# A change to a kernel

A Trainium2 kernel in Tile for eight cores. Each change is traced through the code before it is run; then its result is given, and at the end why.

## The inputs

From the reference program:

~~~python
kernel_name = 'mk_audio_tower_d1_tok_audfeat256_r4_b3420e'
~~~

The reference program's inputs, by name, type and shape, before any split over the cores:

~~~text
x: bfloat16 [64, 256, 128]
L0_tok_filt: bfloat16 [8, 128]
L0_tok_W_k: bfloat16 [1024, 64]
L0_tok_b_k: bfloat16 [64]
L0_attn_x_mix: bfloat16 [6, 64]
L0_attn_W_r: bfloat16 [64, 64]
L0_attn_W_k: bfloat16 [64, 64]
L0_attn_W_v: bfloat16 [64, 64]
L0_attn_W_o: bfloat16 [64, 64]
L0_attn_A_w: bfloat16 [64, 64]
L0_attn_B_w: bfloat16 [64, 64]
L0_attn_b_w: bfloat16 [64]
L0_attn_A_a: bfloat16 [64, 64]
L0_attn_B_a: bfloat16 [64, 64]
L0_attn_b_a: bfloat16 [64]
L0_attn_A_g: bfloat16 [64, 128]
L0_attn_B_g: bfloat16 [128, 64]
L0_attn_k_k: bfloat16 [64]
L0_attn_k_a: bfloat16 [64]
L0_attn_r_k: bfloat16 [64]
L0_attn_gn_w: bfloat16 [64]
L0_attn_gn_b: bfloat16 [64]
L0_ffn_gamma: bfloat16 [64]
L0_ffn_beta: bfloat16 [64]
L0_ffn_Wr: bfloat16 [64, 8]
L0_ffn_br: bfloat16 [8]
L0_ffn_W1: bfloat16 [8, 64, 128]
L0_ffn_b1: bfloat16 [8, 128]
L0_ffn_W2: bfloat16 [8, 128, 64]
L0_ffn_b2: bfloat16 [8, 64]
~~~

## The kernel

This version passes the check below. Parts that the changes do not touch are left out, as marked.

~~~python
import numpy as np
import ml_dtypes
import concourse.bass as bass
from concourse import mybir
F32 = mybir.dt.float32
F16 = mybir.dt.float16
BF16 = mybir.dt.bfloat16
I32 = mybir.dt.int32
U16 = mybir.dt.uint16
ACT = mybir.ActivationFunctionType
OP = mybir.AluOpType
DECAY_SCALE = -0.6065306597126334
KSH = 56.0 * float(np.log(2.0))
NLEV = 7
def _bc(ap, dim, n):
    shape = list(ap.shape)
    shape[dim] = n
    return ap.broadcast_to(shape)
def input_shard_spec():
    return {"x": (("core_a", "core_b", "hbm"), None, None)}
def _consts():
    i = np.arange(128)
    ident = np.eye(128)
    half = (i[:, None] // 64) == (i[None, :] // 64)
    cblk = np.eye(128) - half / 64.0
    tri = (i[:, None] <= i[None, :]) * 1.0
# ... lines 27 to 32 left out
    cdup = np.tile(c64, (2, 2))
    idup = np.tile(np.eye(64), (2, 2))
    d8 = (i[:, None] // 8 == np.arange(8)[None, :]) * 1.0
    pack = np.concatenate([ident, cblk, tri, ones, blk, cdup, idup, avg2, d8], axis=1).astype(np.float16)
    strict = (i[:, None] < i[None, :]) * 1
    incl = (i[:, None] <= i[None, :]) * 1
    maskA = np.concatenate([strict, incl, strict, incl], axis=1).astype(np.uint16)
    lev = []
    for n in range(NLEV):
        s = 1 << n
        j = np.array([c for c in range(128) if (c // s) % 2 == 0])
        m = ((i[:, None] // (2 * s)) == (j[None, :] // (2 * s))) & ((i[:, None] // s) % 2 == 1)
        lev.append(m.astype(np.uint16))
    masks = np.concatenate([maskA] + lev, axis=1)
    return pack, masks
def kernel(tc, ins, outs):
    nc = tc.nc
    out = outs[0]
    pack, masks = _consts()
    c_pack = nc.inline_tensor(pack, name="cpack")
    c_id = nc.inline_tensor(np.eye(128).astype(ml_dtypes.bfloat16), name="cid")
    c_mask = nc.inline_tensor(masks, name="cmask")
    A = lambda n: ins["L0_attn_" + n]
    Fn = lambda n: ins["L0_ffn_" + n]
    x = ins["x"]
    SHARE = {"he0": ("big", 2), "he1": ("big", 2)}
    for a, b in (("og", "t1"), ("sqo", "sqk"), ("sqh", "sqk"), ("h2s", "asb"), ("yg", "tw"), ("repa", "rep"),
                 ("repo", "rep"), ("reph", "rep"), ("gt6", "gt"), ("gt7", "gt"), ("svb", "gt"), ("sq", "sqk"), ("repk", "sgt")):
        SHARE[a] = (b, 1)
    for j in range(8):
        SHARE[f"zs{j // 4}{j % 4}"] = ("zs", 3)
    for j, a in enumerate(("Vt", "ksb", "kf", "gsb")):
        SHARE[f"zq{j}"] = (a, 1)
    with tc.sbuf_pool(name="const", bufs=1) as cp, tc.sbuf_pool(name="work", bufs=1) as work, tc.psum_pool(
        name="ps0", bufs=3
    ) as pp0, tc.psum_pool(name="ps1", bufs=3) as pp1, tc.psum_pool(name="ps2", bufs=2) as pp2:
        pools = [pp0, pp1, pp2]
        def psq(q, shape, dt=F32):
            return pools[q].tile(shape, dt, name=f"ps{q}", tag=f"ps{q}")
        def ctile(shape, dt, name):
            return cp.tile(shape, dt, name=name)
        xtok = [ctile([128, 2, 4, 128], BF16, f"xtok{q}") for q in range(2)]
        def xload(q, eng):
            for hh in range(2):
                eng.dma_start(
                    out=xtok[q][:, hh], in_=x[4 * hh + 2 * q : 4 * hh + 2 * q + 2, :, :].flatten().rearrange("(p f) -> p f", p=128)
                )
        identb = ctile([128, 128], BF16, "identb")
# ... lines 81 to 83 left out
        NBIG = 7
        ident, cblk, tri, ones128, blkc, cdup, idup = (cpk[:, 128 * k : 128 * k + 128] for k in range(NBIG))
# ... lines 86 to 91 left out
        mk = ctile([128, 512 + 64 * NLEV], U16, "mk")
# ... lines 93 to 109 left out
        NA = 9
# ... lines 111 to 117 left out
        VN = [A("b_a"), A("k_k"), A("k_a"), A("r_k"), A("gn_w"), A("gn_b"), Fn("gamma"), Fn("beta")]
        NV = len(VN)
# ... lines 120 to 122 left out
        V_BA, V_KK, V_KA, V_RK, V_GW, V_GB, V_GAM, V_BET = range(NV)
        bwrow = ctile([128, 128], BF16, "bwrow")
# ... lines 125 to 133 left out
        Asb = [work.tile([128, 4, 8, 128], F16, name=f"Asb{q}", tag=f"big_{q}", bufs=2) for q in range(2)]
        Esb = [[[ctile([128, 4, 128], F16, f"Esb{q}{hh}_{n}") for n in range(NLEV)] for hh in range(2)] for q in range(2)]
        XX = [[ctile([128, 1152], F16, f"XX{q}{hh}") for hh in range(2)] for q in range(2)]
        S0 = [ctile([128, 2, 128], BF16, f"S0{q}") for q in range(2)]
        E2 = [ctile([128, 4, 130], BF16, f"E2{q}") for q in range(2)]
        hs = [ctile([128, 2, 258], F16, f"hs{q}") for q in range(2)]
        hcp = [ctile([128, 512], F16, f"hcp{q}") for q in range(2)]
        xnb = [ctile([128, 512], F16, f"xn{q}") for q in range(2)]
        ygs_ = [ctile([128, 512], F16, f"ygs{q}") for q in range(2)]
        c2 = lambda t: t[:, 0:496].rearrange("p (a b) -> p a b", a=2)
        ysb = [[ctile([128, 4, 64], BF16, f"ysb{q}{hh}") for hh in range(2)] for q in range(2)]
        wbd = ctile([128, 2, 8, 128], F16, "wbd")
        bd = ctile([128, 5, 128], F16, "bd")
        kc = ctile([128, 2], F32, "kc")
        nc.vector.memset(xT[0][:, :, 512:520], 0.0)
        nc.vector.memset(xT[1][:, :, 512:520], 0.0)
        nc.vector.memset(kc[:, 0:1], KSH)
        nc.vector.memset(kc[:, 1:2], -KSH)
        for q in range(2):
            nc.vector.memset(hs[q][:, :, 0:1], 0.0)
        act0 = ctile([128, 1], F32, "act0")
        nc.scalar.activation(act0[:], kc[:, 0:1], ACT.Tanh)
        nc.vector.memset(wbd[:], 0.0)
        nc.vector.memset(bd[:], 0.0)
        id8 = work.tile([128, 512], F16, name="id8", tag="ygb_1", bufs=1)
        v8 = lambda t: t.rearrange("p (k i) -> p k i", i=128)
        def fill(q, hh):
            eng = nc.vector if q == 0 else nc.gpsimd
            if hh == 0 and q == 0:
                nc.vector.tensor_copy(v8(id8[:]), _bc(identb[:].unsqueeze(1), 1, 4))
            for w in range(2):
                eng.tensor_copy(XX[q][hh][:, 512 * w : 512 * w + 512], id8[:])
            if q == 1:
                for m in range(1, 4):
                    nc.gpsimd.memset(Asb[1][:, m, 4 * hh : 4 * hh + 4], 0.0)
            for n in range(NLEV):
                eng.tensor_copy(Esb[q][hh][n][:], v8(id8[:]))
        filtT = ctile([128, 8], BF16, "filtT")
        wc = ctile([128, 8, 64], F16, "wc")
        def xtrans(q):
            for hh in range(2):
                tp = psq(q, [128, 4, 128], BF16)
                for j in range(4):
                    nc.tensor.transpose(tp[:, j], xtok[q][:, hh, j], identb[:])
                dst = xT[q][:, hh, 0:512].rearrange("d (p j) -> d j p", j=4)
                if hh == 0:
                    nc.vector.tensor_copy(dst, tp[:])
                else:
                    nc.scalar.copy(dst, tp[:])
        def wtq(q, shape, dt, name):
            tag, n = SHARE.get(name, (name, 1))
            return work.tile(shape, dt, name=f"{name}_{q}", tag=f"{tag}_{q}", bufs=n)
        reps = {}
        def rs_stats(q, sq, nm):
            st = psq(q, [128, 4, 2])
            for c in range(4):
                nc.tensor.matmul(st[:, c], lhsT=sq[:, 128 * c : 128 * c + 128], rhs=avg2[:], start=True, stop=True)
            return st
        def rs_steps(q, st, scale, eps, op, nm, wide=False):
            xx = wtq(q, [128, 8], F32, "nx" + nm)
            yy = wtq(q, [128, 8], F32, "ny" + nm)
            tt = wtq(q, [128, 8], F32, "nt" + nm)
            uu = wtq(q, [128, 8], F32, "nu" + nm)
            rep = wtq(q, [128, 4, 2, 64], F32 if wide else F16, "rep" + nm)
            reps[q, nm] = rep
            bb = lambda t: _bc(t[:].unsqueeze(2), 2, 64)
            V = nc.vector
            return [
                lambda: V.tensor_scalar(xx[:], st[:].rearrange("p a b -> p (a b)"), scale, eps, OP.mult, op),
                lambda: V.tensor_scalar(yy[:].bitcast(I32), xx[:].bitcast(I32), -0.5, 1597463007.0, OP.mult, OP.add),
                lambda: V.tensor_mul(tt[:], yy[:], yy[:]),
                lambda: V.tensor_mul(tt[:], tt[:], xx[:]),
                lambda: V.tensor_scalar(uu[:], tt[:], 0.375, -1.25, OP.mult, OP.add),
                lambda: V.tensor_mul(uu[:], uu[:], tt[:]),
                lambda: V.scalar_tensor_tensor(
                    rep[:].rearrange("p a b c -> p (a b) c"), bb(uu), 1.875, bb(yy), OP.add, OP.mult
                ),
            ]
        def rs_bcast(q, nm, wide=False):
            rep = reps[q, nm]
            bc = psq(q, [128, 512])
            for c in range(4):
                nc.tensor.matmul(
                    bc[:, 128 * c : 128 * c + 128], lhsT=rep[:, c].rearrange("p a b -> p (a b)"),
                    rhs=ident32[:] if wide else ident, start=True, stop=True,
                )
            return bc
        avg2 = ctile([128, 2], BF16, "avg2")
        vec8 = ctile([128, NA], F32, "vec8")
        h_ = [work.tile([128, 512], F16, name=f"h_{q}", tag=f"h_{q}", bufs=1) for q in range(2)]
        aaT = ctile([64, 64], BF16, "aaT")
        vcab = ctile([64, 2, 64], F16, "vcab")
        rm = ctile([64, 2], F32, "rm")
        wm = ctile([64, 2, 8, 64], F16, "wm")
        vec = ctile([128, NV], F32, "vec")
        nkk = ctile([128, 4], F32, "nkk")
        col = lambda k: vec[:, k : k + 1]
        bsf = ctile([64, 5, 64], F16, "bsf")
        rkbd = ctile([128, 128], F16, "rkbd")
        ident32 = ctile([128, 128], F32, "ident32")
        def conv_mm(q, hp, lo, hi):
            for k in range(lo, hi):
                hh, f = divmod(k, 8)
                nc.tensor.matmul(
                    hp[64 * hh : 64 * hh + 64], lhsT=wc[:, f], rhs=xT[q][:, hh, f : f + 512],
                    start=(f == 0), stop=(f == 7),
                )
        def relu(q, hp):
            nc.scalar.activation(h_[q][:], hp[:], ACT.Relu, bias=vec8[:, 8:9])
            nc.gpsimd.tensor_copy(c2(hcp[q]), h_[q][:].rearrange("p (a b) -> p a b", a=2)[:, :, 0:248])
        def center(q):
            hc = psq(q, [128, 512])
            nc.tensor.matmul(hc[:], lhsT=cblk, rhs=h_[q][:], start=True, stop=True)
            sq = wtq(q, [128, 512], BF16, "sq")
            nc.scalar.activation(sq[:], hc[:], ACT.Square)
            return sq
        def hsmul(q, bc):
            nc.vector.tensor_tensor(
                out=hs[q][:, :, 1:257], in0=h_[q][:].rearrange("p (a b) -> p a b", a=2),
                in1=bc[:].rearrange("p (a b) -> p a b", a=2), op=OP.mult,
            )
        def wmul(lo, hi, src):
            nc.vector.tensor_tensor(
                out=wm[:, 1, lo:hi], in0=src, in1=_bc(vec8[0:64, lo:hi].unsqueeze(2), 2, 64), op=OP.mult
            )
            nc.vector.tensor_sub(wm[:, 0, lo:hi], src, wm[:, 1, lo:hi])
        def wprod(d):
            wps = psq(2, [128, 8, 64])
            nc.tensor.matmul(
                wps[:].rearrange("p a b -> p (a b)"), lhsT=cdup[0:64], rhs=wm[:, d].rearrange("p a b -> p (a b)"),
                start=True, stop=True,
            )
            return wps
        def wstore(d, wps):
            nc.vector.tensor_copy(wbd[0:64, d, :, 0:64], wps[0:64])
            nc.scalar.copy(wbd[64:128, d, :, 64:128], wps[64:128])
        ET = mybir.EngineType
        with tc.manual_schedule(engines={ET.PE, ET.Activation, ET.DVE}):
            xtrans(0)
            fps = psq(1, [128, 8], BF16)
            nc.tensor.transpose(fps[:], filt[:], identb[0:8, 0:8])
            nc.vector.tensor_copy(filtT[:], fps[:])
            xtrans(1)
            nc.vector.tensor_tensor(out=wc[:], in0=wk[:], in1=_bc(filtT[:].unsqueeze(2), 2, 64), op=OP.mult)
            hp0 = psq(0, [128, 512])
            conv_mm(0, hp0, 0, 16)
            vps8 = psq(2, [128, NA], BF16)
            nc.tensor.transpose(vps8[:], vrowa[:], identb[0:NA, 0:NA])
            nc.vector.tensor_copy(vec8[:], vps8[:])
            relu(0, hp0)
            aps = psq(2, [64, 64], BF16)
            nc.tensor.transpose(aps[:], aat[:], identb[0:64, 0:64])
            nc.scalar.copy(aaT[:], aps[:])
            nc.vector.tensor_copy(avg2[:], avg2f)
            nc.vector.reduce_sum(rm[:, 0:1], wall[:, 3], axis=mybir.AxisListType.X)
            nc.vector.tensor_scalar(rm[:, 0:1], rm[:, 0:1], -1.0 / 64, None, OP.mult)
            nc.vector.tensor_scalar(vcab[:, 0], wall[:, 3], rm[:, 0:1], None, OP.add)
            wmul(0, 4, wall[:, 0:4])
            hp1 = psq(1, [128, 512])
            conv_mm(1, hp1, 0, 3)
            sq0 = center(0)
            abps = psq(2, [64, 64])
            nc.tensor.matmul(abps[:], lhsT=aaT[:], rhs=ba[:], start=True, stop=True)
            nc.scalar.copy(vcab[:, 1], abps[:])
            conv_mm(1, hp1, 3, 7)
            st0 = rs_stats(0, sq0, "a")
            stp = rs_steps(0, st0, 1.0, 1e-5, OP.add, "a")
            wmul(6, 8, wall[:, 6:8])
            wmul(4, 6, vcab[:])
            for f in stp:
                f()
            w0 = wprod(0)
            w1_ = wprod(1)
            conv_mm(1, hp1, 7, 11)
            bc0 = rs_bcast(0, "a")
            wstore(0, w0)
            hsmul(0, bc0)
            wstore(1, w1_)
            conv_mm(1, hp1, 11, 16)
            relu(1, hp1)
            vps = psq(2, [128, NV], BF16)
            nc.tensor.transpose(vps[:], vrow[:], identb[0:NV, 0:NV])
            nc.vector.tensor_copy(vec[:], vps[:])
            nc.vector.tensor_scalar(nkk[:, 0:1], col(V_KK), -1.0, None, OP.mult)
            nc.vector.tensor_scalar(nkk[:, 1:2], col(V_KA), -0.5, 1.0, OP.mult, OP.add)
            nc.vector.tensor_scalar(nkk[:, 2:3], col(V_KA), 0.5, None, OP.mult)
            nc.vector.tensor_scalar(nkk[:, 3:4], col(V_BA), 0.5, None, OP.mult)
            nc.vector.reduce_sum(rm[:, 1:2], bsrc[:, 3], axis=mybir.AxisListType.X)
            nc.vector.tensor_scalar(rm[:, 1:2], rm[:, 1:2], -1.0 / 64, None, OP.mult)
            nc.vector.tensor_copy(bsf[:, 0:4], bsrc[:, 0:4])
            nc.vector.tensor_scalar(bsf[:, 4], bsrc[:, 3], rm[:, 1:2], None, OP.add)
            bps_ = psq(2, [128, 5, 64])
            nc.tensor.matmul(
                bps_[:].rearrange("p a b -> p (a b)"), lhsT=idup[0:64], rhs=bsf[:].rearrange("p a b -> p (a b)"),
                start=True, stop=True,
            )
            nc.vector.tensor_copy(bd[0:64, :, 0:64], bps_[0:64])
            nc.scalar.copy(bd[64:128, :, 64:128], bps_[64:128])
            nc.vector.tensor_copy(ident32[:], ident)
        nc.gpsimd.tensor_scalar(rkbd[:], blkc, col(V_RK), 0.0, OP.mult, OP.add)
        def ln1(q):
            sq = center(q)
            st = rs_stats(q, sq, "a")
            for f in rs_steps(q, st, 1.0, 1e-5, OP.add, "a"):
                f()
            hsmul(q, rs_bcast(q, "a"))
        for q in range(2):
            nc.gpsimd.memset(Asb[q][:, 0], 0.0)
            nc.gpsimd.memset(S0[q][:], 0.0)
            nc.gpsimd.memset(E2[q][:, :, 0:1], 2.0**56)
        for m in range(1, 4):
            nc.gpsimd.memset(Asb[0][:, m], 0.0)
        for hh in range(2):
            sl = slice(64 * hh, 64 * hh + 64)
            nc.gpsimd.dma_start(out=w1[sl], in_=Fn("W1")[:, :, :].rearrange("e d h -> d e h"))
            nc.gpsimd.dma_start(out=wr[sl], in_=Fn("Wr")[:, :])
            nc.gpsimd.memset(w1bd[64 - 64 * hh : 128 - 64 * hh, hh], 0.0)
        nc.gpsimd.dma_start(out=w2[:], in_=Fn("W2")[:, :, :].rearrange("e h d -> h e d"))
        nc.gpsimd.dma_start(out=b1r[:], in_=Fn("b1")[:, :])
        nc.gpsimd.dma_start(out=brb[:], in_=_bc(Fn("br")[:].unsqueeze(0), 0, 128))
        nc.gpsimd.dma_start(out=b2r[:], in_=_bc(Fn("b2")[:, :].unsqueeze(0), 0, 8))
        for q in range(2):
            for t in (hcp[q], xnb[q], ygs_[q]):
                nc.gpsimd.memset(t[:, 496:512], 0.0)
        ffn = []
        def ffn_prep():
            for hh in range(2):
                sl = slice(64 * hh, 64 * hh + 64)
                nc.gpsimd.tensor_scalar(w1bd[sl, hh], w1[sl], vec[sl, V_GAM : V_GAM + 1], 0.0, OP.mult, OP.add)
            betb = ctile([128, 1], BF16, "betb")
            nc.vector.tensor_copy(betb[:], col(V_BET))
            bps = psq(2, [128, 8])
            for e in range(8):
                nc.tensor.matmul(bps[:, e : e + 1], lhsT=w1[0:64, e], rhs=betb[0:64], start=True, stop=True)
            b1ps = psq(2, [128, 8], BF16)
            nc.tensor.transpose(b1ps[:], b1r[:], identb[0:8, 0:8])
            b1s = ctile([128, 8], F32, "b1s")
            nc.vector.tensor_copy(b1s[:], b1ps[:])
            b1c = ctile([128, 8], F32, "b1c")
            nc.vector.tensor_tensor(out=b1c[:], in0=bps[:], in1=b1s[:], op=OP.add)
            betf = ctile([64, 128], BF16, "betf")
            nc.vector.tensor_copy(betf[:], _bc(betb[0:64], 1, 128))
            rps = psq(2, [128, 8])
            nc.tensor.matmul(rps[:], lhsT=betf[:], rhs=wr[0:64], start=True, stop=True)
            brc = ctile([128, 8], F32, "brc")
            nc.vector.tensor_tensor(out=brc[:], in0=rps[:], in1=brb[:], op=OP.add)
            wrbd = ctile([128, 2, 8], F16, "wrbd")
            nc.gpsimd.memset(wrbd[:], 0.0)
            for hh in range(2):
                sl = slice(64 * hh, 64 * hh + 64)
                nc.gpsimd.tensor_scalar(wrbd[sl, hh], wr[sl], vec[sl, V_GAM : V_GAM + 1], 0.0, OP.mult, OP.add)
            b2p = ctile([64, 8, 64], F16, "b2p")
            nc.gpsimd.tensor_tensor(
                out=b2p[:], in0=_bc(b2r[:].unsqueeze(1), 1, 8), in1=_bc(d8.unsqueeze(2), 2, 64), op=OP.mult
            )
            ffn.append((b1c, brc, wrbd, b2p))
        def stream(q):
            def ps(shape, dt=F32):
                return psq(q, shape, dt)
            def wt(shape, dt, name):
                tag, n = SHARE.get(name, (name, 1))
                return work.tile(shape, dt, name=f"{name}_{q}", tag=f"{tag}_{q}", bufs=n)
            def rsqrt_bc(sq, scale, eps, op, nm, wide=False):
                f = rs_stats(q, sq, nm)
                for step in rs_steps(q, f, scale, eps, op, nm, wide):
                    step()
                return rs_bcast(q, nm, wide)
            h = h_[q]
            def proj(k, pq=q):
                pr = psq(pq, [128, 2, 256])
                nc.tensor.matmul(pr[:], lhsT=wbd[:, 0, k], rhs=hs[q][:, :, 1:257], start=True, stop=False)
                nc.tensor.matmul(pr[:], lhsT=wbd[:, 1, k], rhs=hs[q][:, :, 0:256], start=False, stop=True)
                return pr[:].rearrange("p a b -> p (a b)")
            pw = proj(1)
            tw = wt([128, 512], F16, "tw")
            nc.scalar.activation(tw[:], pw, ACT.Tanh)
            pk = proj(2)
            ksb = wt([128, 512], F16, "ksb")
            nc.scalar.copy(ksb[:], pk)
            sqk = wt([128, 512], BF16, "sqk")
            nc.scalar.activation(sqk[:], pk, ACT.Square, scale=col(V_KK))
            p2 = ps([128, 4, 128])
            for c in range(4):
                nc.tensor.matmul(p2[:, c], lhsT=tw[:, 128 * c : 128 * c + 128], rhs=bd[:, 0], start=True, stop=False)
                nc.tensor.matmul(p2[:, c], lhsT=ones128, rhs=bwrow[:], start=False, stop=True)
            sgt = wt([128, 4, 128], F32, "sgt")
            nc.scalar.activation(sgt[:], p2[:], ACT.Tanh, scale=0.5)
            sg = wt([128, 4, 128], F16, "sg")
            nc.vector.tensor_scalar(sg[:], sgt[:], 0.5, 0.5, OP.mult, OP.add)
            cum = ps([128, 4, 128])
            for c in range(4):
                nc.tensor.matmul(cum[:, c], lhsT=sg[:, c], rhs=tri, start=True, stop=True)
            E3 = wt([128, 512], BF16, "E3")
            nc.scalar.activation(E2[q][:, :, 1:129], cum[:], ACT.Exp, bias=kc[:, 0:1], scale=DECAY_SCALE)
            nc.scalar.activation(
                E3[:], cum[:].rearrange("p a b -> p (a b)"), ACT.Exp, bias=kc[:, 1:2], scale=-DECAY_SCALE
            )
            yield
            pa = proj(5)
            ath = wt([128, 512], F16, "ath")
            nc.scalar.activation(ath[:], pa, ACT.Tanh, bias=nkk[:, 3:4], scale=0.5)
            bck = rsqrt_bc(sqk, 64.0, 1e-24, OP.max, "k", wide=True)
            kkn = wt([128, 512], F16, "kkn")
            nc.vector.scalar_tensor_tensor(kkn[:], ksb[:], nkk[:, 0:1], bck[:], OP.mult, OP.mult)
            asb = wt([128, 512], F16, "asb")
            nc.vector.tensor_scalar(asb[:], ath[:], -0.5, -0.5, OP.mult, OP.add)
            t1 = wt([128, 512], F16, "t1")
            nc.vector.tensor_scalar(t1[:], ath[:], nkk[:, 2:3], nkk[:, 1:2], OP.mult, OP.add)
            aab = wt([128, 512], F16, "aab")
            nc.vector.tensor_mul(aab[:], kkn[:], asb[:])
            kf = wt([128, 512], F16, "kf")
            nc.vector.tensor_mul(kf[:], ksb[:], t1[:])
            bt = wt([128, 512], BF16, "bt")
            kt = wt([128, 512], BF16, "kt")
            ar = wt([128, 4, 2, 128], BF16, "ar")
            v4 = lambda t: t.rearrange("p (a b) -> p a b", a=4)
            nc.vector.tensor_mul(bt[:], aab[:], E3[:])
            nc.vector.tensor_mul(ar[:, :, 0], v4(kkn[:]), E2[q][:, :, 0:128])
            nc.vector.tensor_mul(kt[:], kf[:], E3[:])
            pr = proj(0)
            nc.vector.tensor_mul(ar[:, :, 1], v4(pr), E2[q][:, :, 1:129])
            def pairs(m, hh, pq):
                sl = slice(64 * hh, 64 * hh + 64)
                am = psq(pq, [128, 4, 128])
                src = bt if m < 2 else kt
                for c in range(2):
                    for p in range(2):
                        cg = 2 * p + c
                        nc.tensor.matmul(
                            am[:, 2 * c + p], lhsT=src[sl, 128 * cg : 128 * cg + 128], rhs=ar[sl, cg, m % 2],
                            start=True, stop=True,
                        )
                msk = _bc(mk[:, 128 * m : 128 * m + 128].unsqueeze(1), 1, 4)
                nc.vector.copy_predicated(Asb[q][:, m, 4 * hh : 4 * hh + 4], msk, am[:])
            pairs(0, 0, q)
            pairs(0, 1, q)
            rk = wt([128, 512], F16, "rk")
            nc.vector.tensor_mul(rk[:], pr, kf[:])
            yield
            side = sidework(q, proj, (rk, bt, kt), pairs)
            aux = {}
            def level(n, hh):
                s = 1 << n
                X = XX[q][hh]
                hv = lambda t, two: t.rearrange("p (a two s) -> p a two s", two=2, s=s)[:, :, two]
                pe = ps([128, 256])
                xh = hv(X[:, 0:512], 0)
                ns = 64 // s
                for b in range(4):
                    nc.tensor.matmul(
                        pe[:, 64 * b : 64 * b + 64], lhsT=Asb[q][:, 0, 4 * hh + b], rhs=xh[:, ns * b : ns * b + ns],
                        start=True, stop=True,
                    )
                E = Esb[q][hh][n][:].rearrange("p k i -> p (k i)")
                msk = _bc(mk[:, 512 + 64 * n : 576 + 64 * n].unsqueeze(1), 1, 4)
                eh = hv(E, 0)
                e4 = Esb[q][hh][n][:].rearrange("p k (a two s) -> p k a two s", two=2, s=s)[:, :, :, 0]
                nc.vector.copy_predicated(
                    e4, msk.rearrange("p k (a s) -> p k a s", s=s), pe[:].rearrange("p (k a s) -> p k a s", k=4, s=s)
                )
                last = n == NLEV - 1
                pxt = ps([128, 2, 256])
                xth = hv(X[:, 512:1024], 1)
                if not last:
                    for b in range(4):
                        nc.tensor.matmul(
                            pxt[:, 0, 64 * b : 64 * b + 64], lhsT=X[:, 512 + 128 * b : 640 + 128 * b],
                            rhs=eh[:, ns * b : ns * b + ns], start=True, stop=True,
                        )
                for b in range(4):
                    nc.tensor.matmul(
                        pxt[:, 1, 64 * b : 64 * b + 64], lhsT=E[:, 128 * b : 128 * b + 128],
                        rhs=xth[:, ns * b : ns * b + ns], start=True, stop=True,
                    )
                if last:
                    nc.scalar.copy(xth, pxt[:, 1].rearrange("p (a s) -> p a s", s=s))
                else:
                    w = X[:, 0 : 2 * (512 + s)].rearrange("p (w z) -> p w z", w=2)[:, :, 0:512]
                    w = w.rearrange("p w (a two s) -> p w a two s", two=2, s=s)[:, :, :, 0]
                    nc.scalar.copy(w, pxt[:].rearrange("p w (a s) -> p w a s", s=s))
# ... lines 514 to 595 left out
            def tok(ap, j):
                return ap.rearrange("k (t j) -> k t j", j=4)[:, :, j]
            NT = 128
            heb = {}
            ypb = {}
            def z1(hh, es):
                if hh not in heb:
                    heb[hh] = wt([128, 8, 512], BF16, f"he{hh}")
                sl = slice(64 * hh, 64 * hh + 64)
                for e in es:
                    zp = ps([128, 512])
                    nc.tensor.matmul(zp[:], lhsT=w1bd[:, hh, e], rhs=xnf, start=True, stop=True)
                    nc.scalar.activation(heb[hh][:, e], zp[:], ACT.Gelu, bias=b1c[:, e : e + 1])
# ... lines 609 to 686 left out
            def zexp(e):
                for j in range(4):
                    nc.tensor.matmul(
                        zq[j][:, e], lhsT=tok(heb[1][:, e], j), rhs=w2[:, e], start=True, stop=True
                    )
# ... lines 692 to 702 left out
            zsq = [wt([NT, 8, 64], F16, f"zq{j}") for j in range(4)]
            def zmul(j, lo, hi):
                nc.vector.tensor_tensor(
                    out=zsq[j][:, lo:hi], in0=zq[j][:, lo:hi], in1=_bc(wf[:, 4 + j, lo:hi].unsqueeze(2), 2, 64),
                    op=OP.mult,
                )
# ... lines 709 to 727 left out
        def sidework(q, proj_, rk, pairs):
            def ps(shape, dt=F32):
                return psq(2, shape, dt)
            def wt(shape, dt, name):
                tag, n = SHARE.get(name, (name, 1))
                return work.tile(shape, dt, name=f"{name}_{q}", tag=f"{tag}_{q}", bufs=n)
            def proj(k):
                return proj_(k, 2)
            bt, kt = rk[1], rk[2]
# ... lines 737 to 789 left out
            ggw = wt([128, 512], F16, "ggw")
            nc.gpsimd.tensor_scalar(ggw[:], gsb[:], col(V_GW), 0.0, OP.mult, OP.add)
            yield {"ggw": ggw}
            pv = proj(3)
            vsb = wt([128, 512], F16, "vsb")
            nc.scalar.copy(vsb[:], pv)
            yield {}
            sps = ps([128, 512])
            nc.tensor.matmul(sps[:], lhsT=rkbd[:], rhs=rk[0][:], start=True, stop=True)
            sv = wt([128, 512], F16, "sv")
            nc.vector.tensor_mul(sv[:], sps[:], vsb[:])
            svb = wt([128, 512], F16, "svb")
            nc.gpsimd.tensor_scalar(svb[:], sv[:], 1.0, col(V_GB), OP.mult, OP.add)
            ygb = wt([128, 512], F16, "ygb")
            nc.gpsimd.tensor_mul(ygb[:], svb[:], gsb[:])
            yield {"ygb": ygb}
        live = [stream(0), stream(1)]
        def run(q, n):
            for _ in range(n):
                if next(live[q], None) is not None:
                    pass
        run(0,1)
        fill(0, 0)
        fill(0, 1)
        ln1(1)
        run(0, 2)
        ffn_prep()
        run(1, 2)
        fill(1, 0)
        fill(1, 1)
        run(0, 3)
        run(1, 2)
        run(0, 4)
        run(1, 4)
        run(0, 4)
        run(1, 7)
        run(0, 100)
        run(1, 100)
        every = [[ctile([128, 8, 256], BF16, f"every{q}{hh}") for hh in range(2)] for q in range(2)]
        ov = out[:, :, :].rearrange("(r g s) t c -> g r (s t c)", r=8, g=4).rearrange("g r (p f) -> g p r f", p=124)
        order = [(0, 0), (0, 1), (1, 0), (1, 1)]
        with tc.collective(
            replica_groups=[list(range(8))], shared_outs=[every[q][hh][:] for q, hh in order], sems=4
        ) as cc:
# ... lines 834 to 840 left out
        for k, (q, hh) in enumerate(order):
            eng = (nc.sync, nc.scalar)[k % 2]
            eng.dma_start(out=ov[2 * hh + q], in_=every[q][hh][0:124])
~~~

## The check

Each version is built for the chip and then run in the instruction-level simulator with its race detector on. The run must end, and the outputs must be finite and agree with the reference within bounds. A version can fail by a data race, a semaphore race, a deadlock, NaN or inf, wrong values, a read of memory that it has not written, or a refusal by the build. The simulator fills memory that was never written with NaN and refuses most reads of bytes that still belong to an earlier tile. Tile gives a tile its slot at its first write; tiles of one tag take their slots in the order in which the code first writes them, while other ready work may be reordered; a deadlock over slots is found when the kernel is built.

## Change 1, to the kernel above

~~~diff
--- before.py
+++ after.py
@@ -52,6 +52,7 @@
     c_pack = nc.inline_tensor(pack, name="cpack")
     c_id = nc.inline_tensor(np.eye(128).astype(ml_dtypes.bfloat16), name="cid")
     c_mask = nc.inline_tensor(masks, name="cmask")
+    c_fill = nc.inline_tensor(np.tile(np.eye(128), (1, 8)).astype(np.float16), name="cfill")
     A = lambda n: ins["L0_attn_" + n]
     Fn = lambda n: ins["L0_ffn_" + n]
     x = ins["x"]
@@ -145,6 +146,8 @@
         wbd = ctile([128, 2, 8, 128], F16, "wbd")
         bd = ctile([128, 5, 128], F16, "bd")
         kc = ctile([128, 2], F32, "kc")
+        dum = work.tile([128, 512], F16, name="dum", tag="ygb_1", bufs=1)
+        nc.vector.memset(dum[:], 0.0)
         nc.vector.memset(xT[0][:, :, 512:520], 0.0)
         nc.vector.memset(xT[1][:, :, 512:520], 0.0)
         nc.vector.memset(kc[:, 0:1], KSH)
@@ -155,31 +158,30 @@
         nc.scalar.activation(act0[:], kc[:, 0:1], ACT.Tanh)
         nc.vector.memset(wbd[:], 0.0)
         nc.vector.memset(bd[:], 0.0)
-        id8 = work.tile([128, 512], F16, name="id8", tag="ygb_1", bufs=1)
-        v8 = lambda t: t.rearrange("p (k i) -> p k i", i=128)
-        def fill(q, hh):
-            eng = nc.vector if q == 0 else nc.gpsimd
-            if hh == 0 and q == 0:
-                nc.vector.tensor_copy(v8(id8[:]), _bc(identb[:].unsqueeze(1), 1, 4))
-            for w in range(2):
-                eng.tensor_copy(XX[q][hh][:, 512 * w : 512 * w + 512], id8[:])
-            if q == 1:
-                for m in range(1, 4):
-                    nc.gpsimd.memset(Asb[1][:, m, 4 * hh : 4 * hh + 4], 0.0)
-            for n in range(NLEV):
-                eng.tensor_copy(Esb[q][hh][n][:], v8(id8[:]))
+        def fill(q, n):
+            for hh in range(2):
+                if n < 0:
+                    nc.sync.dma_start(out=XX[q][hh][:, 0:1024], in_=c_fill[:, :])
+                else:
+                    nc.sync.dma_start(out=Esb[q][hh][n][:], in_=c_fill[:, 0:512].rearrange("p (k i) -> p k i", k=4))
+        def warm(n):
+            wp = psq(2, [128, 512])
+            for _ in range(n):
+                nc.tensor.matmul(wp[:], lhsT=dum[:, 0:128], rhs=dum[:], start=True, stop=True)
         filtT = ctile([128, 8], BF16, "filtT")
         wc = ctile([128, 8, 64], F16, "wc")
         def xtrans(q):
+            tps = []
             for hh in range(2):
                 tp = psq(q, [128, 4, 128], BF16)
                 for j in range(4):
                     nc.tensor.transpose(tp[:, j], xtok[q][:, hh, j], identb[:])
+                tps.append(tp)
+            return tps
+        def xcopy(q, tps, engs):
+            for hh in range(2):
                 dst = xT[q][:, hh, 0:512].rearrange("d (p j) -> d j p", j=4)
-                if hh == 0:
-                    nc.vector.tensor_copy(dst, tp[:])
-                else:
-                    nc.scalar.copy(dst, tp[:])
+                (nc.vector.tensor_copy if engs[hh] == "v" else nc.scalar.copy)(dst, tps[hh][:])
         def wtq(q, shape, dt, name):
             tag, n = SHARE.get(name, (name, 1))
             return work.tile(shape, dt, name=f"{name}_{q}", tag=f"{tag}_{q}", bufs=n)
@@ -233,7 +235,7 @@
         ident32 = ctile([128, 128], F32, "ident32")
         def conv_mm(q, hp, lo, hi):
             for k in range(lo, hi):
-                hh, f = divmod(k, 8)
+                f, hh = divmod(k, 2)
                 nc.tensor.matmul(
                     hp[64 * hh : 64 * hh + 64], lhsT=wc[:, f], rhs=xT[q][:, hh, f : f + 512],
                     start=(f == 0), stop=(f == 7),
@@ -265,16 +267,111 @@
             )
             return wps
         def wstore(d, wps):
-            nc.vector.tensor_copy(wbd[0:64, d, :, 0:64], wps[0:64])
+            nc.scalar.copy(wbd[0:64, d, :, 0:64], wps[0:64])
             nc.scalar.copy(wbd[64:128, d, :, 64:128], wps[64:128])
+        P = [{}, {}]
+        def proj_q(q, k, pq):
+            pr = psq(pq, [128, 2, 256])
+            nc.tensor.matmul(pr[:], lhsT=wbd[:, 0, k], rhs=hs[q][:, :, 1:257], start=True, stop=False)
+            nc.tensor.matmul(pr[:], lhsT=wbd[:, 1, k], rhs=hs[q][:, :, 0:256], start=False, stop=True)
+            return pr[:].rearrange("p a b -> p (a b)")
+        def pairs_q(q, m, hh, pq):
+            sl = slice(64 * hh, 64 * hh + 64)
+            am = psq(pq, [128, 4, 128])
+            src = P[q]["bt"] if m < 2 else P[q]["kt"]
+            ar = P[q]["ar"]
+            for c in range(2):
+                for p in range(2):
+                    cg = 2 * p + c
+                    nc.tensor.matmul(
+                        am[:, 2 * c + p], lhsT=src[sl, 128 * cg : 128 * cg + 128], rhs=ar[sl, cg, m % 2],
+                        start=True, stop=True,
+                    )
+            msk = _bc(mk[:, 128 * m : 128 * m + 128].unsqueeze(1), 1, 4)
+            nc.vector.copy_predicated(Asb[q][:, m, 4 * hh : 4 * hh + 4], msk, am[:])
+        v4 = lambda t: t.rearrange("p (a b) -> p a b", a=4)
+        def s_w(q):
+            pw = proj_q(q, 1, q)
+            tw = P[q]["tw"] = wtq(q, [128, 512], F16, "tw")
+            nc.scalar.activation(tw[:], pw, ACT.Tanh)
+        def s_k(q):
+            pk = proj_q(q, 2, q)
+            sqk = P[q]["sqk"] = wtq(q, [128, 512], BF16, "sqk")
+            nc.scalar.activation(sqk[:], pk, ACT.Square, scale=col(V_KK))
+            ksb = P[q]["ksb"] = wtq(q, [128, 512], F16, "ksb")
+            nc.scalar.copy(ksb[:], pk)
+        def s_p2(q):
+            tw = P[q]["tw"]
+            p2 = psq(q, [128, 4, 128])
+            for c in range(4):
+                nc.tensor.matmul(p2[:, c], lhsT=tw[:, 128 * c : 128 * c + 128], rhs=bd[:, 0], start=True, stop=False)
+                nc.tensor.matmul(p2[:, c], lhsT=ones128, rhs=bwrow[:], start=False, stop=True)
+            sgt = P[q]["sgt"] = wtq(q, [128, 4, 128], F32, "sgt")
+            nc.scalar.activation(sgt[:], p2[:], ACT.Tanh, scale=0.5)
+        def s_sg(q):
+            sg = P[q]["sg"] = wtq(q, [128, 4, 128], F16, "sg")
+            nc.vector.tensor_scalar(sg[:], P[q]["sgt"][:], 0.5, 0.5, OP.mult, OP.add)
+            cum = P[q]["cum"] = psq(q, [128, 4, 128])
+            for c in range(4):
+                nc.tensor.matmul(cum[:, c], lhsT=sg[:, c], rhs=tri, start=True, stop=True)
+        def s_exp(q):
+            cum = P[q]["cum"]
+            E3 = P[q]["E3"] = wtq(q, [128, 512], BF16, "E3")
+            nc.scalar.activation(
+                E3[:], cum[:].rearrange("p a b -> p (a b)"), ACT.Exp, bias=kc[:, 1:2], scale=-DECAY_SCALE
+            )
+            nc.scalar.activation(E2[q][:, :, 1:129], cum[:], ACT.Exp, bias=kc[:, 0:1], scale=DECAY_SCALE)
+        def s_a(q):
+            pa = proj_q(q, 5, q)
+            ath = wtq(q, [128, 512], F16, "ath")
+            nc.scalar.activation(ath[:], pa, ACT.Tanh, bias=nkk[:, 3:4], scale=0.5)
+            asb = P[q]["asb"] = wtq(q, [128, 512], F16, "asb")
+            nc.gpsimd.tensor_scalar(asb[:], ath[:], -0.5, -0.5, OP.mult, OP.add)
+            t1 = P[q]["t1"] = wtq(q, [128, 512], F16, "t1")
+            nc.gpsimd.tensor_scalar(t1[:], ath[:], nkk[:, 2:3], nkk[:, 1:2], OP.mult, OP.add)
+        def s_st(q):
+            st = rs_stats(q, P[q]["sqk"], "k")
+            P[q]["nk"] = rs_steps(q, st, 64.0, 1e-24, OP.max, "k", wide=True)
+        def s_nk(q, lo, hi):
+            for f in P[q]["nk"][lo:hi]:
+                f()
+        def s_bck(q):
+            P[q]["bck"] = rs_bcast(q, "k", True)
+        def s_kf(q):
+            kf = P[q]["kf"] = wtq(q, [128, 512], F16, "kf")
+            nc.vector.tensor_mul(kf[:], P[q]["ksb"][:], P[q]["t1"][:])
+        def s_kkn(q):
+            D = P[q]
+            kkn = D["kkn"] = wtq(q, [128, 512], F16, "kkn")
+            nc.vector.scalar_tensor_tensor(kkn[:], D["ksb"][:], nkk[:, 0:1], D["bck"][:], OP.mult, OP.mult)
+            aab = wtq(q, [128, 512], F16, "aab")
+            nc.vector.tensor_mul(aab[:], kkn[:], D["asb"][:])
+            bt = D["bt"] = wtq(q, [128, 512], BF16, "bt")
+            nc.vector.tensor_mul(bt[:], aab[:], D["E3"][:])
+            ar = D["ar"] = wtq(q, [128, 4, 2, 128], BF16, "ar")
+            nc.vector.tensor_mul(ar[:, :, 0], v4(kkn[:]), E2[q][:, :, 0:128])
+        def s_pr(q):
+            P[q]["pr"] = proj_q(q, 0, q)
+        def s_kt(q):
+            kt = P[q]["kt"] = wtq(q, [128, 512], BF16, "kt")
+            nc.vector.tensor_mul(kt[:], P[q]["kf"][:], P[q]["E3"][:])
+        def s_ar1(q):
+            D = P[q]
+            nc.vector.tensor_mul(D["ar"][:, :, 1], v4(D["pr"]), E2[q][:, :, 1:129])
+            rk = D["rk"] = wtq(q, [128, 512], F16, "rk")
+            nc.vector.tensor_mul(rk[:], D["pr"], D["kf"][:])
         ET = mybir.EngineType
         with tc.manual_schedule(engines={ET.PE, ET.Activation, ET.DVE}):
-            xtrans(0)
+            warm(5)
+            tp0 = xtrans(0)
             fps = psq(1, [128, 8], BF16)
             nc.tensor.transpose(fps[:], filt[:], identb[0:8, 0:8])
             nc.vector.tensor_copy(filtT[:], fps[:])
-            xtrans(1)
+            xcopy(0, tp0, "vs")
+            tp1 = xtrans(1)
             nc.vector.tensor_tensor(out=wc[:], in0=wk[:], in1=_bc(filtT[:].unsqueeze(2), 2, 64), op=OP.mult)
+            xcopy(1, tp1, "vs")
+            warm(4)
             hp0 = psq(0, [128, 512])
             conv_mm(0, hp0, 0, 16)
             vps8 = psq(2, [128, NA], BF16)
@@ -283,34 +380,37 @@
             relu(0, hp0)
             aps = psq(2, [64, 64], BF16)
             nc.tensor.transpose(aps[:], aat[:], identb[0:64, 0:64])
-            nc.scalar.copy(aaT[:], aps[:])
+            nc.vector.tensor_copy(aaT[:], aps[:])
+            hp1 = psq(1, [128, 512])
+            conv_mm(1, hp1, 0, 4)
             nc.vector.tensor_copy(avg2[:], avg2f)
+            nc.vector.tensor_copy(ident32[:], ident)
             nc.vector.reduce_sum(rm[:, 0:1], wall[:, 3], axis=mybir.AxisListType.X)
             nc.vector.tensor_scalar(rm[:, 0:1], rm[:, 0:1], -1.0 / 64, None, OP.mult)
             nc.vector.tensor_scalar(vcab[:, 0], wall[:, 3], rm[:, 0:1], None, OP.add)
             wmul(0, 4, wall[:, 0:4])
-            hp1 = psq(1, [128, 512])
-            conv_mm(1, hp1, 0, 3)
             sq0 = center(0)
             abps = psq(2, [64, 64])
             nc.tensor.matmul(abps[:], lhsT=aaT[:], rhs=ba[:], start=True, stop=True)
-            nc.scalar.copy(vcab[:, 1], abps[:])
-            conv_mm(1, hp1, 3, 7)
+            nc.vector.tensor_copy(vcab[:, 1], abps[:])
+            conv_mm(1, hp1, 4, 10)
             st0 = rs_stats(0, sq0, "a")
             stp = rs_steps(0, st0, 1.0, 1e-5, OP.add, "a")
             wmul(6, 8, wall[:, 6:8])
             wmul(4, 6, vcab[:])
+            w0 = wprod(0)
+            w1_ = wprod(1)
+            conv_mm(1, hp1, 10, 16)
+            relu(1, hp1)
+            wstore(0, w0)
             for f in stp:
                 f()
-            w0 = wprod(0)
-            w1_ = wprod(1)
-            conv_mm(1, hp1, 7, 11)
             bc0 = rs_bcast(0, "a")
-            wstore(0, w0)
+            wstore(1, w1_)
+            sq1 = center(1)
+            st1 = rs_stats(1, sq1, "a")
+            stp1 = rs_steps(1, st1, 1.0, 1e-5, OP.add, "a")
             hsmul(0, bc0)
-            wstore(1, w1_)
-            conv_mm(1, hp1, 11, 16)
-            relu(1, hp1)
             vps = psq(2, [128, NV], BF16)
             nc.tensor.transpose(vps[:], vrow[:], identb[0:NV, 0:NV])
             nc.vector.tensor_copy(vec[:], vps[:])
@@ -327,22 +427,58 @@
                 bps_[:].rearrange("p a b -> p (a b)"), lhsT=idup[0:64], rhs=bsf[:].rearrange("p a b -> p (a b)"),
                 start=True, stop=True,
             )
+            s_w(0)
             nc.vector.tensor_copy(bd[0:64, :, 0:64], bps_[0:64])
             nc.scalar.copy(bd[64:128, :, 64:128], bps_[64:128])
-            nc.vector.tensor_copy(ident32[:], ident)
+            s_k(0)
+            for f in stp1:
+                f()
+            bc1 = rs_bcast(1, "a")
+            s_p2(0)
+            s_st(0)
+            hsmul(1, bc1)
+            s_nk(0, 0, 6)
+            s_a(0)
+            s_sg(0)
+            s_w(1)
+            s_nk(0, 6, 7)
+            s_exp(0)
+            s_bck(0)
+            s_k(1)
+            s_p2(1)
+            s_kf(0)
+            s_kkn(0)
+            s_st(1)
+            s_pr(0)
+            s_a(1)
+            s_nk(1, 0, 2)
+            s_sg(1)
+            s_nk(1, 2, 6)
+            pairs_q(0, 0, 0, 0)
+            pairs_q(0, 0, 1, 0)
+            s_nk(1, 6, 7)
+            s_exp(1)
+            s_bck(1)
+            s_kt(0)
+            s_ar1(0)
+            s_kf(1)
+            s_kkn(1)
+            s_pr(1)
+            pairs_q(1, 0, 0, 1)
+            pairs_q(1, 0, 1, 1)
+            s_kt(1)
+            s_ar1(1)
         nc.gpsimd.tensor_scalar(rkbd[:], blkc, col(V_RK), 0.0, OP.mult, OP.add)
-        def ln1(q):
-            sq = center(q)
-            st = rs_stats(q, sq, "a")
-            for f in rs_steps(q, st, 1.0, 1e-5, OP.add, "a"):
-                f()
-            hsmul(q, rs_bcast(q, "a"))
+        for n in range(-1, NLEV):
+            for q in range(2):
+                fill(q, n)
         for q in range(2):
-            nc.gpsimd.memset(Asb[q][:, 0], 0.0)
+            nc.gpsimd.memset(Asb[q][:, 0].bitcast(F32), 0.0)
             nc.gpsimd.memset(S0[q][:], 0.0)
             nc.gpsimd.memset(E2[q][:, :, 0:1], 2.0**56)
-        for m in range(1, 4):
-            nc.gpsimd.memset(Asb[0][:, m], 0.0)
+        for q in range(2):
+            for m in range(1, 4):
+                nc.gpsimd.memset(Asb[q][:, m].bitcast(F32), 0.0)
         for hh in range(2):
             sl = slice(64 * hh, 64 * hh + 64)
             nc.gpsimd.dma_start(out=w1[sl], in_=Fn("W1")[:, :, :].rearrange("e d h -> d e h"))
@@ -399,77 +535,11 @@
                     step()
                 return rs_bcast(q, nm, wide)
             h = h_[q]
-            def proj(k, pq=q):
-                pr = psq(pq, [128, 2, 256])
-                nc.tensor.matmul(pr[:], lhsT=wbd[:, 0, k], rhs=hs[q][:, :, 1:257], start=True, stop=False)
-                nc.tensor.matmul(pr[:], lhsT=wbd[:, 1, k], rhs=hs[q][:, :, 0:256], start=False, stop=True)
-                return pr[:].rearrange("p a b -> p (a b)")
-            pw = proj(1)
-            tw = wt([128, 512], F16, "tw")
-            nc.scalar.activation(tw[:], pw, ACT.Tanh)
-            pk = proj(2)
-            ksb = wt([128, 512], F16, "ksb")
-            nc.scalar.copy(ksb[:], pk)
-            sqk = wt([128, 512], BF16, "sqk")
-            nc.scalar.activation(sqk[:], pk, ACT.Square, scale=col(V_KK))
-            p2 = ps([128, 4, 128])
-            for c in range(4):
-                nc.tensor.matmul(p2[:, c], lhsT=tw[:, 128 * c : 128 * c + 128], rhs=bd[:, 0], start=True, stop=False)
-                nc.tensor.matmul(p2[:, c], lhsT=ones128, rhs=bwrow[:], start=False, stop=True)
-            sgt = wt([128, 4, 128], F32, "sgt")
-            nc.scalar.activation(sgt[:], p2[:], ACT.Tanh, scale=0.5)
-            sg = wt([128, 4, 128], F16, "sg")
-            nc.vector.tensor_scalar(sg[:], sgt[:], 0.5, 0.5, OP.mult, OP.add)
-            cum = ps([128, 4, 128])
-            for c in range(4):
-                nc.tensor.matmul(cum[:, c], lhsT=sg[:, c], rhs=tri, start=True, stop=True)
-            E3 = wt([128, 512], BF16, "E3")
-            nc.scalar.activation(E2[q][:, :, 1:129], cum[:], ACT.Exp, bias=kc[:, 0:1], scale=DECAY_SCALE)
-            nc.scalar.activation(
-                E3[:], cum[:].rearrange("p a b -> p (a b)"), ACT.Exp, bias=kc[:, 1:2], scale=-DECAY_SCALE
-            )
-            yield
-            pa = proj(5)
-            ath = wt([128, 512], F16, "ath")
-            nc.scalar.activation(ath[:], pa, ACT.Tanh, bias=nkk[:, 3:4], scale=0.5)
-            bck = rsqrt_bc(sqk, 64.0, 1e-24, OP.max, "k", wide=True)
-            kkn = wt([128, 512], F16, "kkn")
-            nc.vector.scalar_tensor_tensor(kkn[:], ksb[:], nkk[:, 0:1], bck[:], OP.mult, OP.mult)
-            asb = wt([128, 512], F16, "asb")
-            nc.vector.tensor_scalar(asb[:], ath[:], -0.5, -0.5, OP.mult, OP.add)
-            t1 = wt([128, 512], F16, "t1")
-            nc.vector.tensor_scalar(t1[:], ath[:], nkk[:, 2:3], nkk[:, 1:2], OP.mult, OP.add)
-            aab = wt([128, 512], F16, "aab")
-            nc.vector.tensor_mul(aab[:], kkn[:], asb[:])
-            kf = wt([128, 512], F16, "kf")
-            nc.vector.tensor_mul(kf[:], ksb[:], t1[:])
-            bt = wt([128, 512], BF16, "bt")
-            kt = wt([128, 512], BF16, "kt")
-            ar = wt([128, 4, 2, 128], BF16, "ar")
-            v4 = lambda t: t.rearrange("p (a b) -> p a b", a=4)
-            nc.vector.tensor_mul(bt[:], aab[:], E3[:])
-            nc.vector.tensor_mul(ar[:, :, 0], v4(kkn[:]), E2[q][:, :, 0:128])
-            nc.vector.tensor_mul(kt[:], kf[:], E3[:])
-            pr = proj(0)
-            nc.vector.tensor_mul(ar[:, :, 1], v4(pr), E2[q][:, :, 1:129])
+            proj = lambda k, pq=q: proj_q(q, k, pq)
+            ksb, kf, bt, kt, ar, pr = (P[q][n] for n in ("ksb", "kf", "bt", "kt", "ar", "pr"))
             def pairs(m, hh, pq):
-                sl = slice(64 * hh, 64 * hh + 64)
-                am = psq(pq, [128, 4, 128])
-                src = bt if m < 2 else kt
-                for c in range(2):
-                    for p in range(2):
-                        cg = 2 * p + c
-                        nc.tensor.matmul(
-                            am[:, 2 * c + p], lhsT=src[sl, 128 * cg : 128 * cg + 128], rhs=ar[sl, cg, m % 2],
-                            start=True, stop=True,
-                        )
-                msk = _bc(mk[:, 128 * m : 128 * m + 128].unsqueeze(1), 1, 4)
-                nc.vector.copy_predicated(Asb[q][:, m, 4 * hh : 4 * hh + 4], msk, am[:])
-            pairs(0, 0, q)
-            pairs(0, 1, q)
-            rk = wt([128, 512], F16, "rk")
-            nc.vector.tensor_mul(rk[:], pr, kf[:])
-            yield
+                pairs_q(q, m, hh, pq)
+            rk = P[q]["rk"]
             side = sidework(q, proj, (rk, bt, kt), pairs)
             aux = {}
             def level(n, hh):
@@ -808,23 +878,13 @@
             for _ in range(n):
                 if next(live[q], None) is not None:
                     pass
-        run(0,1)
-        fill(0, 0)
-        fill(0, 1)
-        ln1(1)
-        run(0, 2)
+        run(0,4)
         ffn_prep()
-        run(1, 2)
-        fill(1, 0)
-        fill(1, 1)
-        run(0, 3)
-        run(1, 2)
-        run(0, 4)
-        run(1, 4)
-        run(0, 4)
-        run(1, 7)
-        run(0, 100)
-        run(1, 100)
+        run(1,4)
+        run(0,4)
+        run(1,7)
+        run(0,100)
+        run(1,100)
         every = [[ctile([128, 8, 256], BF16, f"every{q}{hh}") for hh in range(2)] for q in range(2)]
         ov = out[:, :, :].rearrange("(r g s) t c -> g r (s t c)", r=8, g=4).rearrange("g r (p f) -> g p r f", p=124)
         order = [(0, 0), (0, 1), (1, 0), (1, 1)]
~~~

### Trace

1. The hunks in order:
   - A new DRAM constant `c_fill`, [128, 1024] fp16.
   - `dum`, on tag `ygb_1` with `bufs=1`, is set to zero by VectorE and replaces `id8`.
   - `fill` becomes sync DMAs into `XX` and `Esb`. `warm(n)` writes a `ps2` tile. `xtrans` is split into transposes and `xcopy`.
   - `conv_mm` swaps the roles of `f` and `hh`. `wstore` moves wholly to ScalarE.
   - The first part of `stream` becomes `s_w` ... `s_ar1`, with tiles kept in `P[q]`; `asb` and `t1` move to GpSimd.
   - The manual block is reordered and now contains those steps for both `q`, including `pairs_q(q, 0, ...)`.
   - After the block come the fills, then the memsets of `Asb`, `S0` and `E2`, with a `bitcast(F32)` on `Asb`.
   - `stream` loses its first two yields and reads `P[q]`. The `run` calls are regrouped.

2. `dum` and `warm`. `nc.vector.memset(dum[:], 0.0)` writes all 512 columns before `warm(5)` reads `dum[:, 0:128]` and `dum[:]`. One matmul output of 512 fp32 is 2 KiB, one bank. The only other printed user of `ygb_1` is `ygb` in `sidework(1)`, written long after the last warm matmul. Nobody reads `wp`, so its slot is free once its matmuls end. That closes.

3. `conv_mm`. Trip k=0 gives f=0, hh=0; k=1 gives f=0, hh=1; k=8 gives f=4, hh=0; k=15 gives f=7, hh=1. Two groups are now open at once in one bank. Does the `start=True` of hh=1 clear the bits of hh=0? The outputs are partitions 0-63 and 64-127. The Trainium skill's PSUM page puts the zero region at bank times the 32-partition quadrants written, and calls groups in different quadrants independent. The groups do not touch. The splits 0-4, 4-10, 10-16 cover all sixteen trips.

4. PSUM slots in the manual order. Can PE block on a slot whose reader sits behind it?
   - `ps2` (two slots): wp, wp, vps8, aps, abps, w0, w1_, vps, bps_. `w0` needs `aps`, freed by the VectorE copy to `aaT`; `w1_` needs `abps`, freed by the copy to `vcab[:, 1]`; `vps` needs `wstore(0, w0)`; `bps_` needs `wstore(1, w1_)`. Each reader is coded earlier.
   - `ps0` (three slots): tp, tp, hp0, hc, st0, bc0, pw, pk, p2, st, pa, cum, bck, pr, am, am. `p2` needs `bc0`, read by `hsmul(0, bc0)` earlier. The first `am` needs `cum`, read by `s_exp(0)` earlier; the second needs `bck`, read by `s_kkn(0)` earlier. `pr` stays live until `s_ar1(0)`, taking one slot of three.
   - `ps1` repeats this, with `bc1` freed by `hsmul(1, bc1)` and the last `am` by `s_kkn(1)`.
   No cycle appears.

5. SBUF tags. `repk` shares `sgt_q`, one slot. `sgt` is written in `s_p2(0)` and read in `s_sg(0)`; `repk` is first written by step 6, `s_nk(0, 6, 7)`, coded after `s_sg(0)`. For q=1, `s_sg(1)` also precedes `s_nk(1, 6, 7)`. `sq` and `sqk` share a slot: `sq0` is last read by `rs_stats(0, sq0, "a")` before `s_k(0)` writes `sqk`. These orders agree with the slots.

6. GpSimd operands. `asb` and `t1` read `ath` and `nkk`, all SBUF, so the ban on GpSimd touching PSUM is not met. `nkk` is written by VectorE before `s_a(0)`. The two pointer scalars of `t1` are both fp32. The fp32 view of `Asb[q][:, m]` spans 1024 fp16 elements, 512 words, and zero has the same bytes.

7. `E2`, column 0. In the block `s_exp(q)` writes only `E2[q][:, :, 1:129]`. Then `s_kkn` runs `nc.vector.tensor_mul(ar[:, :, 0], v4(kkn[:]), E2[q][:, :, 0:128])`, which includes column 0. Who writes column 0 first? The printed writer is `nc.gpsimd.memset(E2[q][:, :, 0:1], 2.0**56)`, placed after the `with tc.manual_schedule(...)` block, hence after `s_kkn(0)` and `s_kkn(1)`. In the passing code the multiplication stood in `stream`, first advanced by `run(0,1)`, after that memset. The move reversed the two.

8. Could the memset still run first, since GpSimd is not in the manual set? Tile derives dependencies from the order in which accesses are traced: the read is recorded first, so the later memset becomes a write after a read and waits for the multiplication. `E2` is a fresh `ctile` in the `bufs=1` const pool. For c = 0 to 3, columns `E2[q][:, c, 0]` are therefore read on all 128 partitions with no write before them, on every schedule.

9. `Asb` shows the same inversion. `pairs_q(0, 0, 0, 0)` does `nc.vector.copy_predicated(Asb[q][:, m, 4 * hh : 4 * hh + 4], msk, am[:])` with m=0 inside the block, and `nc.gpsimd.memset(Asb[q][:, 0].bitcast(F32), 0.0)` comes after. The predicated copy goes onto an unwritten tile, and then the memset wipes all eight blocks of m=0. `level` would read `Asb[q][:, 0, 4 * hh + b]` as zeros, so the inverse would stay at identity: finite wrong values, later than step 7. For m=1 to 3 the memsets still precede the `pairs` calls made through `sidework`; those lines are left out.

10. Does the mask hide step 7? `am` column 0 becomes NaN from `ar[sl, cg, 0]`, and the strict mask (`i < j`) has no true entry at j=0, so `Asb` is not given it. The NaN nevertheless sits in `ar` itself, which `stream` takes from `P[q]`; its further uses are partly left out. The unwritten read has already happened at the multiplication.

11. The rest. The fills write `XX[q][hh][:, 0:1024]` from 1024 columns and `Esb` from 512 viewed as [128, 4, 128]; shapes agree, and `level` reads them only after the fills are traced. Dropping two yields turns the old first six steps of stream 0 into four, which `run(0,4)` matches. Stream 1 is regrouped, and `ffn_prep()` still precedes later stages.

12. Weighing. Slots, banks and operands hold. The reads of `E2[q][:, :, 0:1]` before their memset are certain and come first, in `s_kkn(0)`; the wiping of `Asb[q][:, 0]` comes after. Because the simulator fills such bytes with NaN, the event may be reported as NaN, but its nature is a read of memory never written. The forecast is a failure by an unwritten read, with NaN as the next likely label.

Verdict before the run: it reads memory that it has not written, or goes out of bounds (chance of passing: 3 in 100).

### Result

The version read memory that it had not written, or went out of bounds.

~~~text
concourse.bass_interp.WorkerFailure: Worker process crashed during simulation: 1 (exit code 1), 2 (exit code 1), 3 (exit code 1), 4 (exit code 1), 5 (exit code 1), 6 (exit code 1), 7 (exit code 1), 8 (exit code 1)
Worker 1 raised RuntimeError: Attempt to read data for sbuf tensor E20_200 (id: 65) accessed memory that's partially uninitialized
(The other workers' errors are in this exception's `raised`, and on stderr.)
~~~

## Trying a fix

Steps 7 and 8 found it: `E20_200` in Worker 1's message is `E2[0]`, whose column 0 `s_kkn(0)` reads before its memset. Step 9's inversion on `Asb[q][:, 0]` is the same slip. Both memsets must be traced before the manual block.

~~~diff
--- before.py
+++ after.py
@@ -362,4 +362,7 @@
             nc.vector.tensor_mul(rk[:], D["pr"], D["kf"][:])
         ET = mybir.EngineType
+        for q in range(2):
+            nc.gpsimd.memset(E2[q][:, :, 0:1], 2.0**56)
+            nc.gpsimd.memset(Asb[q][:, 0].bitcast(F32), 0.0)
         with tc.manual_schedule(engines={ET.PE, ET.Activation, ET.DVE}):
             warm(5)
@@ -474,7 +477,5 @@
                 fill(q, n)
         for q in range(2):
-            nc.gpsimd.memset(Asb[q][:, 0].bitcast(F32), 0.0)
             nc.gpsimd.memset(S0[q][:], 0.0)
-            nc.gpsimd.memset(E2[q][:, :, 0:1], 2.0**56)
         for q in range(2):
             for m in range(1, 4):
~~~

Both memsets are now traced before `s_kkn` and `pairs_q`, so the multiplication and the predicated copy wait for them, and nothing wipes block m=0 afterwards. No tile is added; `Asb` is still the first tile written on its tag. The remaining risk is a fault hidden by the early crash: the interleaved groups of `conv_mm` or a left-out line that relies on the old order. The other moved operands all have earlier writers, so a pass is likely. Chance of passing: 87 in 100.

The patched version passed the check.

The run confirms that the unwritten read is gone and that the patched version agrees with the reference; it was not run on a chip. The patch cures the fault and keeps every part of the change. No run tested the `Asb` move alone. "must be traced before the manual block" is too strict: before `s_kkn` and `pairs_q` would do. "The other moved operands all have earlier writers" guesses at left-out lines for `mk` and `bwrow`.

## Why change 1 failed

The deciding rule, that bytes never written may as a rule not be read, comes from the check's text. Tile takes dependencies from the traced order, so a memset traced after a read can wait for that read but never feed it. In the first kernel the `E2` and `Asb[q][:, 0]` memsets stood before `run(0,1)`, the call that first advanced `stream`.

A chip would be harmed too: nothing has put 2**56 into column 0 when it is read, and the wiped `Asb` would leave the corrections in `level` zero (not run).

The trace in hindsight. Step 7 decided it, with step 8 fixing the order. The `ps1` line of step 4 is loose: "repeats this" leaves out that the list begins with `fps`, then two tp, hp1, hc, st1, bc1. Its words on the last `am` mean that it takes the slot of `bck`, which `s_kkn(1)` frees. Its conclusion holds.

The result settles the label left open in step 12: an unwritten read, not NaN. The second fault, in step 9, was not reached by the failing run; the patched version lacks it, since that memset moved too. Steps 9 and 10 rested partly on left-out lines.

To carry over. When compute is moved ahead into an earlier block, list every byte it reads, boundary columns included, and check that each initialising write, a memset or a load, is still coded before the first read or predicated write.
